# Scheduling barriers between the steps of the attention stages and the generator work interleaved with them

A Trainium2 kernel in Tile, reviewed for correctness before it was run.

## The reference

~~~python
import numpy as np
import jax
import jax.numpy as jnp
def _softmax(x, axis=-1):
    return jax.nn.softmax(x, axis=axis)
def _gelu(x):
    return jax.nn.gelu(x, approximate=True)
def _silu(x):
    return jax.nn.silu(x)
def _sigmoid(x):
    return jax.nn.sigmoid(x)
def _layernorm(x, axis=-1, eps=1e-5):
    m = jnp.mean(x, axis=axis, keepdims=True)
    v = jnp.var(x, axis=axis, keepdims=True)
    return (x - m) / jnp.sqrt(v + eps)
def _scatter_add(tgt, idx, src, axis=0):
    return tgt.at[idx].add(src)
def _segment_sum(src, seg, n):
    return jax.ops.segment_sum(src, seg, n)
kernel_name = 'mk_conv_attn_hybrid_d2_conv_nchw128_231ba3'
def setup_inputs(seed: int = 0):
    np.random.seed(seed)
    _w = jnp.asarray
    def _rec_inputs():
        import jax
        import jax.numpy as jnp
        _gk = jax.random.key(seed)
        x = -0.0005207 + 1.001 * jax.random.normal(jax.random.fold_in(_gk, 1), (4, 128, 64, 64), jnp.float32)
        return x
    x = _rec_inputs()
    def _L0_conv_setup():
        import jax, jax.numpy as jnp
        import numpy as np
        def _prelu(x, a):
            return jnp.where(x >= 0, x, a * x)
        def _conv1x1(x, w, b, a):
            y = jnp.einsum('oc,nchw->nohw', w, x) + b[None, :, None, None]
            return _prelu(y, a)
        key = jax.random.key(seed)
        ks = jax.random.split(key, 8)
        N, C, H, W = (4, 128, 64, 64)
        Cr = C // 2
        sC = 1.0 / np.sqrt(C)
        x = jax.random.normal(ks[0], (N, C, H, W), dtype=jnp.float32)
        w1 = jax.random.normal(ks[1], (Cr, C), dtype=jnp.float32) * sC
        b1 = jnp.zeros((Cr,), dtype=jnp.float32)
        a1 = jnp.asarray(0.25, dtype=jnp.float32)
        w2 = jax.random.normal(ks[2], (Cr, C), dtype=jnp.float32) * sC
        b2 = jnp.zeros((Cr,), dtype=jnp.float32)
        a2 = jnp.asarray(0.25, dtype=jnp.float32)
        wa = jax.random.normal(ks[3], (C, C), dtype=jnp.float32) * sC
        ba = jnp.zeros((C,), dtype=jnp.float32)
        aa = jnp.asarray(0.25, dtype=jnp.float32)
        return {'x': x, 'w1': w1, 'b1': b1, 'a1': a1, 'w2': w2, 'b2': b2, 'a2': a2, 'wa': wa, 'ba': ba, 'aa': aa}
    _L0_conv_all = _L0_conv_setup()
    _L0_conv_in = {k: v for k, v in _L0_conv_all.items() if k in ('w1', 'b1', 'a1', 'w2', 'b2', 'a2', 'wa', 'ba', 'aa', )}
    del _L0_conv_all
    def _L1_attn_setup():
        import jax, jax.numpy as jnp
        import numpy as np
        D = 128
        key = jax.random.key(seed)
        k0, k1, k2, k3 = jax.random.split(key, 4)
        B, S = (4, 4096)
        inp = jax.random.normal(k0, (B, S, D), dtype=jnp.float32)
        Wq = jax.random.normal(k1, (D, D), dtype=jnp.float32) * (1.0 / np.sqrt(D))
        Wk = jax.random.normal(k2, (D, D), dtype=jnp.float32) * (1.0 / np.sqrt(D))
        Wv = jax.random.normal(k3, (D, D), dtype=jnp.float32) * (1.0 / np.sqrt(D))
        return {'input': inp, 'Wq': Wq, 'Wk': Wk, 'Wv': Wv}
    _L1_attn_all = _L1_attn_setup()
    _L1_attn_in = {k: v for k, v in _L1_attn_all.items() if k in ('Wq', 'Wk', 'Wv', )}
    del _L1_attn_all
    def _L1_ffn_setup():
        import jax, jax.numpy as jnp
        import numpy as np
        B, S, D, E, H, O, K = (512, 2048, 128, 64, 512, 128, 8)
        key = jax.random.key(seed)
        k0, k1, k2, k3 = jax.random.split(key, 4)
        x = jax.random.normal(k0, (B, S, D), dtype=jnp.float32)
        gate_w = jax.random.normal(k1, (E, D), dtype=jnp.float32) * (1.0 / np.sqrt(D))
        gate_b = jnp.zeros((E,), dtype=jnp.float32)
        weight1 = jax.random.uniform(k2, (E, D + 1, H), dtype=jnp.float32, minval=-1.0, maxval=1.0) * (1.0 / np.sqrt(D + 1))
        weight2 = jax.random.uniform(k3, (E, H + 1, O), dtype=jnp.float32, minval=-1.0, maxval=1.0) * (1.0 / np.sqrt(H + 1))
        return {'x': x, 'gate_w': gate_w, 'gate_b': gate_b, 'weight1': weight1, 'weight2': weight2}
    _L1_ffn_all = _L1_ffn_setup()
    _L1_ffn_in = {k: v for k, v in _L1_ffn_all.items() if k in ('gate_w', 'gate_b', 'weight1', 'weight2', )}
    del _L1_ffn_all
    return {
        "x": x,
        "L0_conv_w1": _L0_conv_in["w1"],
        "L0_conv_b1": _L0_conv_in["b1"],
        "L0_conv_a1": _L0_conv_in["a1"],
        "L0_conv_w2": _L0_conv_in["w2"],
        "L0_conv_b2": _L0_conv_in["b2"],
        "L0_conv_a2": _L0_conv_in["a2"],
        "L0_conv_wa": _L0_conv_in["wa"],
        "L0_conv_ba": _L0_conv_in["ba"],
        "L0_conv_aa": _L0_conv_in["aa"],
        "L1_attn_Wq": _L1_attn_in["Wq"],
        "L1_attn_Wk": _L1_attn_in["Wk"],
        "L1_attn_Wv": _L1_attn_in["Wv"],
        "L1_ffn_gate_w": _L1_ffn_in["gate_w"],
        "L1_ffn_gate_b": _L1_ffn_in["gate_b"],
        "L1_ffn_weight1": _L1_ffn_in["weight1"],
        "L1_ffn_weight2": _L1_ffn_in["weight2"],
    }
def reference(x, L0_conv_w1, L0_conv_b1, L0_conv_a1, L0_conv_w2, L0_conv_b2, L0_conv_a2, L0_conv_wa, L0_conv_ba, L0_conv_aa, L1_attn_Wq, L1_attn_Wk, L1_attn_Wv, L1_ffn_gate_w, L1_ffn_gate_b, L1_ffn_weight1, L1_ffn_weight2):
    import jax
    import jax.numpy as jnp
    def _L0_conv_ref(x, w1, b1, a1, w2, b2, a2, wa, ba, aa):
        import jax, jax.numpy as jnp
        import numpy as np
        def _prelu(x, a):
            return jnp.where(x >= 0, x, a * x)
        def _conv1x1(x, w, b, a):
            y = jnp.einsum('oc,nchw->nohw', w, x) + b[None, :, None, None]
            return _prelu(y, a)
        N, C, H, W = x.shape
        HW = H * W
        e1 = _conv1x1(x, w1, b1, a1).reshape(N, -1, HW)
        e2 = _conv1x1(x, w2, b2, a2).reshape(N, -1, HW)
        asm = _conv1x1(x, wa, ba, aa).reshape(N, C, HW)
        score = jnp.einsum('nci,ncj->nij', e1, e2)
        score = jax.nn.softmax(score, axis=2)
        out = jnp.einsum('nij,ncj->nci', score, asm)
        return out.reshape(N, C, H, W)
    def _L1_attn_ref(input, Wq, Wk, Wv):
        import jax, jax.numpy as jnp
        import numpy as np
        D = 128
        q = jnp.einsum('bsd,ed->bse', input, Wq)
        k = jnp.einsum('bsd,ed->bse', input, Wk)
        v = jnp.einsum('bsd,ed->bse', input, Wv)
        scores = jnp.einsum('bqe,bke->bqk', q, k) / D
        attn = jax.nn.softmax(scores, axis=2)
        return jnp.einsum('bqk,bke->bqe', attn, v)
    def _L1_ffn_ref(x, gate_w, gate_b, weight1, weight2):
        import jax, jax.numpy as jnp
        import numpy as np
        B, S, D, E, H, O, K = (512, 2048, 128, 64, 512, 128, 8)
        Bn, Sn, Dn = x.shape
        logits = jnp.einsum('bsd,ed->bse', x, gate_w) + gate_b
        probs = jax.nn.softmax(logits, axis=1)
        vals, idx = jax.lax.top_k(probs.transpose(0, 2, 1), K)
        topv = vals.transpose(0, 2, 1)
        topi = idx.transpose(0, 2, 1)
        flat_idx = topi.reshape(Bn, K * E)
        gathered = jnp.take_along_axis(x, flat_idx[:, :, None], axis=1)
        gathered = gathered.reshape(Bn, K, E, Dn)
        pooled = jnp.einsum('bked,bke->bed', gathered, topv)
        ones = jnp.ones((E, Bn, 1), dtype=x.dtype)
        h = jnp.concatenate([pooled.transpose(1, 0, 2), ones], axis=-1)
        h = jax.nn.gelu(jnp.einsum('ebd,edh->ebh', h, weight1), approximate=False)
        h = jnp.concatenate([h, ones], axis=-1)
        out = jnp.einsum('ebh,eho->ebo', h, weight2)
        out = out.transpose(1, 0, 2)
        weighted = jnp.einsum('beo,bke->bkeo', out, topv).reshape(Bn, K * E, O)
        outputs = jnp.zeros((Bn, Sn, O), dtype=x.dtype)
        outputs = outputs.at[jnp.arange(Bn)[:, None], flat_idx].add(weighted)
        return outputs
    def _gn(v, G=32, eps=1e-5):
        B_, C_, H_, W_ = v.shape
        g = v.reshape(B_, G, C_ // G, H_, W_)
        m = jnp.mean(g, axis=(2, 3, 4), keepdims=True)
        s = jnp.var(g, axis=(2, 3, 4), keepdims=True)
        return ((g - m) / jnp.sqrt(s + eps)).reshape(v.shape)
    def _ln_c(v, eps=1e-6):
        m = jnp.mean(v, axis=1, keepdims=True)
        s = jnp.var(v, axis=1, keepdims=True)
        return (v - m) / jnp.sqrt(s + eps)
    def _ln_t(v, eps=1e-5):
        m = jnp.mean(v, axis=-1, keepdims=True)
        s = jnp.var(v, axis=-1, keepdims=True)
        return (v - m) / jnp.sqrt(s + eps)
    def _to_tokens(v):
        B_, C_, H_, W_ = v.shape
        return v.reshape(B_, C_, H_ * W_).transpose(0, 2, 1)
    def _from_tokens(t, like):
        B_, C_, H_, W_ = like.shape
        return t.transpose(0, 2, 1).reshape(B_, C_, H_, W_)
    x = x + _L0_conv_ref(_gn(x), L0_conv_w1, L0_conv_b1, L0_conv_a1, L0_conv_w2, L0_conv_b2, L0_conv_a2, L0_conv_wa, L0_conv_ba, L0_conv_aa)
    t = _to_tokens(x)
    t = t + _L1_attn_ref(_ln_t(t), L1_attn_Wq, L1_attn_Wk, L1_attn_Wv)
    t = t + _L1_ffn_ref(_ln_t(t), L1_ffn_gate_w, L1_ffn_gate_b, L1_ffn_weight1, L1_ffn_weight2)
    x = _from_tokens(t, x)
    return x
~~~

## The kernel before

This version passed the check below.

Parts that the change does not touch are left out, as marked.

~~~python
from collections import deque
from contextlib import ExitStack
import concourse.bass as bass
import concourse.tile as tile
from concourse import mybir
from concourse.masks import make_identity
from concourse._compat import with_exitstack
F32 = mybir.dt.float32
AF = mybir.ActivationFunctionType
ALU = mybir.AluOpType
AX = mybir.AxisListType
PSUM = bass.MemoryType.PSUM
P = 128
BLK = 512
GN_EPS = 1e-5
LN_EPS = 1e-5
SCORE_COLS = {0: (slice(0, P),), 1: (slice(0, P // 2), slice(P // 2, P))}
@with_exitstack
def tile_unshifted(
    ctx: ExitStack, tc: tile.TileContext, a: dict, out: bass.AP, all_sum, all_inv, top_sum, top_inv
):
    nc = tc.nc
    x = a["x"]
    B, C, S = x.shape
    E, D1, H = a["weight1"].shape
    O = a["weight2"].shape[2]
    CR = a["w12T"].shape[1] // 2
    assert C == P and D1 == P + 1 and O == P and 2 * CR == P and 2 * E == P and B == 4
    NB = S // BLK
    NJ = S // P
    SUB = BLK // P
    NP = NJ // 2
    NG = NP // 2
    NHC = H // P
    GS = C // 32
    const = ctx.enter_context(tc.tile_pool(name="const", bufs=1))
    keep = ctx.enter_context(tc.tile_pool(name="keep", bufs=1))
    small = ctx.enter_context(tc.tile_pool(name="small", bufs=2))
    dram = ctx.enter_context(tc.tile_pool(name="dram", bufs=1, space=bass.MemoryType.DRAM))
    ps_sc = ctx.enter_context(tc.tile_pool(name="ps_sc", bufs=2, space=PSUM))
    ps_av = ctx.enter_context(tc.tile_pool(name="ps_av", bufs=1, space=PSUM))
    ps_ms = ctx.enter_context(tc.tile_pool(name="ps_ms", bufs=2, space=PSUM))
    seq = ctx.enter_context(tc.tile_pool(name="seq", bufs=2))
    ends = {name: ctx.enter_context(ExitStack()) for name in ("blk", "att", "prep")}
    pools = {
        name: ends[name].enter_context(tc.tile_pool(name=name, bufs=2, side=side))
# ... lines 47 to 49 left out
    def sc_tile(name):
        return ps_sc.tile([P, 2, BLK], F32, tag="sc", name=name)
    def ms_tile(name):
        return ps_ms.tile([P, BLK], F32, tag="ms", name=name)
    def block_tile(tag, name, bufs=2):
        pool = pools[of_pool.get(tag, "blk")]
        return pool.tile([P, BLK], F32, tag=tag, name=name, bufs=bufs)
    def dram_tile(shape, name):
        return dram.tile(shape, F32, tag=name, name=name)
# ... lines 59 to 71 left out
    first_x = seq.tile([P, S], F32, tag="v", name="first_x")
# ... lines 73 to 75 left out
    def const_load(name, shape, src):
        t = const.tile(shape, F32, tag=name, name=name)
# ... lines 78 to 81 left out
    a12 = const.tile([P, 1], F32, tag="a12", name="a12")
# ... lines 83 to 93 left out
    gate_b = const.tile([P, 1], F32, tag="gate_b", name="gate_b")
    w2b = const.tile([P, O], F32, tag="w2b", name="w2b")
# ... lines 96 to 99 left out
    ident = const.tile([P, P], F32, tag="ident", name="ident")
    make_identity(nc, ident)
    ones = const.tile([P, P], F32, tag="ones", name="ones")
    nc.gpsimd.memset(ones, 1.0)
    mhalf = const.tile([P, SUB], F32, tag="mhalf", name="mhalf")
    nc.gpsimd.memset(mhalf, -0.5)
    last = const.tile([P, P], F32, tag="last", name="last")
# ... lines 107 to 111 left out
    unfold = const.tile([P, P], F32, tag="unfold", name="unfold")
    nc.gpsimd.tensor_sub(unfold, ident, last)
    avg_g = const.tile([P, P], F32, tag="avg_g", name="avg_g")
# ... lines 115 to 124 left out
    def inv_sqrt(dst, var, eps, k, name):
        v = small.tile([P, SUB], F32, tag="iv", name=f"{name}_v")
        y = small.tile([P, SUB], F32, tag="iy", name=f"{name}_y")
        z = small.tile([P, SUB], F32, tag="iz", name=f"{name}_z")
# ... lines 129 to 135 left out
    def group_norm(b, first=None):
        st = small.tile([P, NB, 6], F32, tag="gn_st", name=f"gn_st{b}")
# ... lines 138 to 145 left out
        mv = small.tile([P, 2], F32, tag="gn_mv", name=f"gn_mv{b}")
# ... lines 147 to 150 left out
        ab = const.tile([P, 2], F32, tag=f"gn{b}", name=f"gn{b}")
        nc.vector.tensor_copy(ab[:, 0:1], pm[:, 0:1])
        d = small.tile([P, 2], F32, tag="gn_d", name=f"gn_d{b}")
# ... lines 154 to 176 left out
    def conv(b, whole=None):
        kA = seq.tile([P, NP, P], F32, tag="k", name=f"e2_{b}")
        vT = seq.tile([P, NJ, C], F32, tag="v", name=f"asm{b}")
# ... lines 180 to 225 left out
    SQ = 32
# ... lines 227 to 238 left out
    def norm_tokens(src, dst, name):
        nch = dst.shape[2]
        st = small.tile([P, SUB, 6], F32, tag="ln_st", name=f"{name}_st")
        mv = small.tile([P, SUB, 2], F32, tag="ln_mv", name=f"{name}_mv")
        rs = small.tile([P, SUB], F32, tag="ln_rs", name=f"{name}_rs")
# ... lines 244 to 258 left out
    def attn_keys(b):
        kA = seq.tile([P, S], F32, tag="k", name=f"t{b}")
        vT = seq.tile([P, NJ, C], F32, tag="v", name=f"tt{b}")
# ... lines 262 to 286 left out
    HC = C // 2
    mixed = {}
    def mix_values(b):
        vT = values[b, 1]
        mixed[b] = st = seq.tile([P, NP, 3, HC], F32, tag="mixed", name=f"mixed{b}", bufs=1)
# ... lines 292 to 302 left out
    wqk = const.tile([P, P], F32, tag="wqk", name="wqk")
    wvd = const.tile([P, C + 1], F32, tag="wvd", name="wvd")
# ... lines 305 to 338 left out
    def products():
# ... lines 340 to 342 left out
        if g == 0:
            avs[b, layer, n] = ps_av.tile([P, 2, BLK], F32, tag="av", name=f"av{b}_{layer}_{n}")
# ... lines 345 to 357 left out
    HB = BLK // 2
    def mix(pt, name):
        tt = pools["att"].tile([P, 2, BLK], F32, tag="sx", name=name, bufs=4).rearrange(
# ... lines 361 to 388 left out
    def attention(b, layer):
# ... lines 390 to 392 left out
        for n in range(NB):
            q = queries[b, layer, n]
            for g in range(NG):
# ... lines 396 to 411 left out
                for i, ps in enumerate(pss):
                    pt = pools["att"].tile(
# ... lines 414 to 423 left out
                elif g == 0:
                    sums[b, n] = pools["att"].tile(
# ... lines 426 to 448 left out
        nc.tensor.matmul(pd, lhsT=ones, rhs=c1, start=True, stop=True)
        r = block_tile("inv", f"inv{nm}")
        nc.vector.reciprocal(r, pd)
        nc.gpsimd.tensor_mul(u, u, r)
        nc.gpsimd.tensor_add(all_inv, all_inv, r)
        xp = block_tile("xp", f"xp{nm}")
        nc.gpsimd.tensor_add(xp, resid.pop((b, 0, n)), u)
        yield
        turn_to_tokens(xp, block_tile("tb", f"xt{nm}"), x1T[b][n])
    def finish_attn(b, n):
        nm = f"{b}_1_{n}"
        av = avs.pop((b, 1, n))
        u, c0, c1 = (block_tile(t, f"{t}{nm}") for t in ("u", "c0", "c1"))
        sw = block_tile("sw", f"sw{nm}", 1)
        lo, hi = slice(0, HC), slice(HC, C)
        nc.scalar.copy(c0, av[:, 0, :])
        nc.scalar.copy(c1, av[:, 1, :])
        nc.scalar.copy(sw[lo, :], av[hi, 1, :])
        nc.scalar.copy(sw[hi, :], av[lo, 1, :])
        one, two = slice(0, HB), slice(HB, BLK)
        nc.vector.tensor_add(c1, c1, sw)
        nc.vector.tensor_add(u[:, two], c1[:, one], c1[:, two])
        nc.vector.tensor_add(u[:, two], u[:, two], c0[:, one])
        nc.vector.tensor_add(u[:, one], c1[:, two], c0[:, two])
        nc.vector.tensor_add(u[hi, one], u[hi, one], c0[hi, one])
        nc.vector.tensor_add(u[hi, one], u[hi, one], sw[hi, one])
        yield
        xq = resid.pop((b, 1, n)).rearrange("p (s c) -> p s c", c=C)
        xT = block_tile("inv", f"xT{nm}").rearrange("p (s c) -> p s c", c=C)
        for k, (s0, ns) in enumerate(((0, 3), (3, 1))):
            pv = ms_tile(f"pv{nm}_{k}")[:, : ns * (C + 1)].rearrange("p (s c) -> p s c", c=C + 1)
            for s in range(ns):
                for h in range(2):
                    nc.tensor.matmul(
                        pv[bass.ts(h, HC), s, :],
                        lhsT=u[:, (s0 + s) * P + h * HC : (s0 + s) * P + (h + 1) * HC], rhs=wvd,
                        start=True, stop=True,
                    )
            i = slice((b * NB + n) * SUB + s0, (b * NB + n) * SUB + s0 + ns)
            nc.vector.tensor_copy(top_sum[:, i], pv[:, :, C])
            nc.vector.reciprocal(top_inv[:, i], pv[:, :, C])
            for s in range(ns):
                nc.vector.scalar_tensor_tensor(
                    xT[:, s0 + s, :], in0=pv[:, s, :C],
                    scalar=top_inv[:, i.start + s : i.start + s + 1], in1=xq[:, s0 + s, :],
                    op0=ALU.mult, op1=ALU.add,
                )
        yield
        tb = pools["blk"].tile([P, SUB, C], F32, tag="tb", name=f"tb{nm}")
        tg = block_tile("c1", f"tg{nm}")
        if b == B - 1 and n == NB - 1:
            norm_tokens(xT, tb, f"l2_{b}_{n}")
            nc.sync.dma_start(out=tokens[b][n], in_=tb)
            xp = block_tile("xp", f"xp{nm}")
            to_channels(xT, xp, f"x2_{b}_{n}")
            nc.sync.dma_start(out=x2[b][n], in_=xp)
            yield
            to_channels(tb, tg, f"l2_{b}_{n}")
        else:
            turn_to_channels(
                xT.rearrange("p s c -> p (s c)"), block_tile("xp", f"xt{nm}"), x2[b][n]
            )
            yield
            norm_tokens(xT, tb, f"l2_{b}_{n}")
            nc.sync.dma_start(out=tokens[b][n], in_=tb)
            turn_to_channels(
                tb.rearrange("p s c -> p (s c)"), block_tile("c0", f"tt{nm}"), t2[b][n]
            )
            yield
            yield
            nc.sync.dma_start(out=tg, in_=t2[b][n])
            yield
        yield
        if n == 0:
            if b % 2 == 0:
                M[b // 2] = keep.tile([P, S], F32, tag="M", name=f"M{b // 2}")
            cand[b] = small.tile([P, NB, 8], F32, tag="cand", name=f"cand{b}")
        hs = slice((b % 2) * E, (b % 2 + 1) * E)
        pg = ms_tile(f"pg{b}_{n}")
        m = M[b // 2][hs, bass.ts(n, BLK)]
        for h in range(2):
            part = slice(h * E, (h + 1) * E)
            nc.tensor.matmul(
                pg[part, :HB], lhsT=gate, rhs=tg[:, bass.ts(h, HB)], start=True, stop=True
            )
        for h in range(2):
            part = slice(h * E, (h + 1) * E)
            nc.scalar.activation(
                m[:, bass.ts(h, HB)], pg[part, :HB], AF.Identity, bias=gate_b[part, :]
            )
        nc.vector.max(out=cand[b][hs, n, :], in_=m)
    PAD = 32
    pooled = keep.tile([P, E, B], F32, tag="pooled", name="pooled")
    twin = const.tile([P, 2, E], F32, tag="twin", name="twin")
    for h in range(2):
        nc.gpsimd.tensor_add(twin[:, h, :], ident[:, :E], ident[:, E:])
    inv_tot = keep.tile([P, B // 2], F32, tag="inv_tot", name="inv_tot")
    def load_tokens(b, tok, n):
        nc.sync.dma_start(out=tok[:, bass.ts(n, SUB), :], in_=tokens[b][n])
    def route(b, take):
        hs = slice((b % 2) * E, (b % 2 + 1) * E)
        m = M[b // 2][hs, :]
        neg = small.tile([P, 1], F32, tag="r_neg", name=f"r_neg{b}")
        tot = small.tile([P, 4], F32, tag="r_tot", name=f"r_tot{b}")
        top = small.tile([P, 8], F32, tag="r_top", name=f"r_top{b}")
        nc.vector.max(out=top[hs, :], in_=cand[b][hs].rearrange("p n k -> p (n k)"))
        nc.vector.tensor_scalar(neg[hs, :], top[hs, 0:1], -1.0, None, op0=ALU.mult)
        z = take("z")[hs, :]
        nc.vector.match_replace(
            out=z, in_to_replace=top[hs, :], in_values=m, imm_value=-3.0e38
        )
        yield
        own = take("e")
        ex = m if own is None else own[hs, :]
        quarter = [bass.ts(i, S // 4) for i in range(4)]
        for i, part in enumerate(quarter):
            nc.scalar.activation(
                ex[:, part], m[:, part], AF.Exp, bias=neg[hs, :], accum_out=tot[hs, i : i + 1]
            )
            if i % 2 == 1:
                yield
        tok = take("tok")
        for n in range(NB - 1 if b == B - 1 else 0, NB):
            load_tokens(b, tok, n)
        inv = inv_tot[hs, b // 2 : b // 2 + 1]
        nc.vector.tensor_reduce(tot[hs, 0:1], tot[hs, :], axis=AX.X, op=ALU.add)
        nc.vector.reciprocal(inv, tot[hs, 0:1])
        subtract = nc.vector.tensor_sub if b == B - 1 else nc.gpsimd.tensor_sub
        for i, part in enumerate(quarter):
            nc.scalar.activation(z[:, part], z[:, part], AF.Exp, bias=neg[hs, :])
            subtract(m[:, part], ex[:, part], z[:, part])
            if i % 2 == 1:
                yield
        p2 = ms_tile(f"inv2_{b}")
        nc.tensor.matmul(
            p2[:, 0:1], lhsT=twin[hs].rearrange("p h e -> p (h e)"), rhs=inv, start=True, stop=True
        )
        inv2 = small.tile([P, 1], F32, tag="r_inv2", name=f"inv2_{b}")
        nc.vector.tensor_copy(inv2, p2[:, 0:1])
        mT = take("mT")
        per = BLK // E
        def pool_tokens(pp, js):
            for j in js:
                nc.tensor.matmul(
                    pp[bass.ts(j % 2, E), :C], lhsT=mT[:, j, :], rhs=tok[:, j, :],
                    start=(j < 2), stop=(j >= NJ - 2),
                )
        for g in range(NJ // per):
            pm = ms_tile(f"pmt{b}_{g}")
            for s in range(per):
                nc.tensor.transpose(
                    pm[:, bass.ts(s, E)], m[:, bass.ts(g * per + s, P)], ident[hs, hs]
                )
            nc.scalar.copy(mT[:, bass.ts(g, per), :], pm.rearrange("p (s e) -> p s e", e=E))
            yield
        pp = ms_tile(f"pp{b}")
        pool_tokens(pp, range(NJ))
        if b == 1:
            nc.sync.dma_start(out=first_pair, in_=M[0])
        halves = take("halves")[:, :C]
        nc.vector.tensor_scalar(halves, pp[:, :C], inv2, None, op0=ALU.mult)
        yield
        pq = ms_tile(f"pool{b}")
        nc.tensor.matmul(pq[:, :E], lhsT=halves, rhs=twin[:, 0, :], start=True, stop=True)
        nc.vector.tensor_copy(pooled[:, :, b], pq[:, :E])
        yield
    def run(gen):
        for _ in gen:
            pass
    def step_after():
        while after:
            try:
                next(after[0])
                return
            except StopIteration:
                after.popleft()
    def idle(k):
        for _ in range(k):
            yield
    def done_after(gen):
        yield from idle(NG + 1)
        yield from gen
    def chain(*gens):
        for g in gens:
            yield from g
    def query(b, layer, n):
        return conv_query(b, n) if layer == 0 else attn_query(b, n)
    def stage(b, layer, beside, then, ahead=None, pace=(6, 3)):
        coming = iter(())
        for k in range(pace[0]):
            next(ahead or iter(()), None)
        for n, g in attention(b, layer):
            step_after()
            if g == 1:
                coming = query(b, layer, n + 1) if n + 1 < NB else then and query(*then, 0)
                coming = coming or iter(())
            next(coming, None)
            if n == 0 and ahead:
                for _ in range(pace[1]):
                    next(ahead, None)
            else:
                next(beside, None)
        run(coming)
        run(beside)
    run(group_norm(0, first_x))
    first_conv = conv(0, first_x)
    for _ in range(3):
        next(first_conv)
    run(query(0, 0, 0))
    def take_from_seq(b):
        def take(what):
            if what == "e":
                return None
            if what == "halves":
                return block_tile("c0", f"{what}{b}")
            shape, tag = {
                "z": ([P, S], "k"), "tok": ([P, NJ, C], "k"), "mT": ([P, NJ, E], "v")
            }[what]
            return seq.tile(shape, F32, tag=tag, name=f"{what}{b}")
        return take
    EG = 4
    W = {}
    def weights(g, pool, tag):
        e0 = g * EG
        W[g] = w = pool.tile([P, 2, EG * H], F32, tag=tag, name=f"w{g}")
        nc.sync.dma_start(
            out=w[:, 0, :].rearrange("d (e h) -> d e h", e=EG),
            in_=a["weight1"][e0 : e0 + EG, 0 : D1 - 1, :].rearrange("e d h -> d e h"),
        )
        nc.sync.dma_start(
            out=w[:, 1, :].rearrange("p (e c o) -> p e c o", e=EG, c=NHC),
            in_=a["weight2"][e0 : e0 + EG, 0:H, :].rearrange("e (p c) o -> p e c o", c=NHC),
        )
    def first_weights():
        yield from idle(2)
        weights(0, seq, "k")
        yield from idle(4)
        weights(1, seq, "v")
        yield
    stage(0, 0, chain(group_norm(1), conv(1), weights_qk()), (1, 0), ahead=first_conv, pace=(3, 3))
    stage(1, 0, chain(group_norm(2), attn_keys(0), mix_values(0)), (0, 1))
    stage(0, 1, chain(group_norm(3), conv(2)), (2, 0))
    stage(2, 0, chain(done_after(route(0, take_from_seq(0))), attn_keys(1), mix_values(1)), (1, 1))
    stage(1, 1, conv(3), (3, 0))
    stage(3, 0, chain(done_after(route(1, take_from_seq(1))), attn_keys(2), mix_values(2)), (2, 1))
    stage(2, 1, attn_keys(3), (3, 1))
    ends["prep"].close()
    stage(3, 1, chain(done_after(route(2, take_from_seq(2))), first_weights()), None,
          ahead=mix_values(3), pace=(2, 1))
    products()
    ends["att"].close()
    ring = ctx.enter_context(tc.tile_pool(name="ring", bufs=4, side="right", reuse_waits="tile"))
    w1b = seq.tile([E, H], F32, tag="mixed", name="w1b", bufs=1)
    nc.sync.dma_start(out=w1b, in_=a["weight1"][:, D1 - 1, :])
    last_tok = seq.tile([P, NJ, C], F32, tag="v", name=f"tok{B - 1}")
    for n in range(NB - 1):
        load_tokens(B - 1, last_tok, n)
    for g in range(2, 6):
        weights(g, ring, "w")
    while after:
        step_after()
    ends["blk"].close()
    late = ctx.enter_context(tc.tile_pool(name="late", bufs=1, reuse_waits="tile"))
    w1bT = late.tile([P, NHC, E], F32, tag="w1bT", name="w1bT")
    pw = ms_tile("pw")
    for c in range(NHC):
        nc.tensor.transpose(
            pw[:, bass.ts(c, E)], w1b.rearrange("e (p c) -> e c p", c=NHC)[:, c, :], ident[:E, :E]
        )
    nc.scalar.copy(w1bT.rearrange("p c e -> p (c e)"), pw[:, : NHC * E])
    pooledT = late.tile([P, E, PAD], F32, tag="pooledT", name="pooledT")
    nc.gpsimd.memset(pooledT, 0.0)
    def take_late(what):
        if what == "tok":
            return last_tok
        shape, pool, tag = {
            "z": ([P, S], late, "z"), "e": ([P, S], seq, "k"), "mT": ([P, NJ, E], seq, "mixed"),
            "halves": ([P, H], late, "hp"),
        }[what]
        return pool.tile(
            shape, F32, tag=tag, name=f"{what}{B - 1}", bufs=2 if tag in ("k", "v", "hp") else 1
        )
    run(route(B - 1, take_late))
    nc.vector.tensor_copy(pooledT[:, :, 0:B], pooled)
    weights(6, seq, "k")
    weights(7, late, "z")
    weights(8, seq, "v")
    for g in range(9, E // EG):
        weights(g, ring, "w")
    outT = late.tile([P, B, E], F32, tag="outT", name="outT")
    osb = seq.tile([P, E // EG, O], F32, tag="mixed", name="osb", bufs=1)
    half_g = E // EG // 2
    pht = ps_av.tile([P, 2, BLK], F32, tag="av", name="pht")
    hps, hTs, pos = {}, {}, {}
    def first_product(g):
        ph = ms_tile(f"ph{g}")
        for j in range(EG):
            nc.tensor.matmul(
                ph[bass.ts(j, PAD), :], lhsT=pooledT[:, g * EG + j, :],
                rhs=W[g][:, 0, bass.ts(j, H)], start=True, stop=True,
            )
        hps[g] = hp = late.tile([P, H], F32, tag="hp", name=f"hp{g}", bufs=2)
        nc.vector.tensor_copy(hp, ph)
    def hidden(g):
        pt, hp = pht[:, g % 2, :], hps.pop(g)
        for c in range(NHC):
            nc.tensor.transpose(
                pt[:, bass.ts(c, P)], hp.rearrange("p (q c) -> p c q", c=NHC)[:, c, :], ident
            )
        hTs[g] = hT = late.tile([P, NHC, EG, PAD], F32, tag="hT", name=f"hT{g}", bufs=2)
        nc.vector.tensor_tensor(
            hT, pt.rearrange("p (c j b) -> p c j b", c=NHC, j=EG),
            w1bT[:, :, bass.ts(g, EG)].unsqueeze(3).to_broadcast([P, NHC, EG, PAD]), op=ALU.add,
        )
        nc.scalar.activation(hT, hT, AF.Gelu)
    def second_product(g):
        half, k = divmod(g, half_g)
        if k == 0:
            pos[half] = sc_tile(f"po{half}").rearrange("p k c -> p (k c)").rearrange(
                "p (g o) -> p g o", o=O
            )
        w2 = W[g][:, 1, :].rearrange("p (e c o) -> p e c o", e=EG, c=NHC)
        hT = hTs.pop(g)
        for c in range(NHC):
            for j in range(EG):
                nc.tensor.matmul(
                    pos[half][bass.ts(j, PAD), k, :], lhsT=hT[:, c, j, :], rhs=w2[:, j, c, :],
                    start=(c == 0), stop=(c == NHC - 1),
                )
        if k == half_g - 1:
            nc.vector.tensor_copy(osb[:, bass.ts(half, half_g), :], pos[half])
    for g in range(E // EG + 2):
        if g < E // EG:
            first_product(g)
        if 0 <= g - 1 < E // EG:
            hidden(g - 1)
        if 0 <= g - 2:
            second_product(g - 2)
    for q in range(E // EG // EG):
        pt = ms_tile(f"pot{q}")
        for k in range(EG):
            nc.tensor.transpose(pt[:, bass.ts(k, P)], osb[:, q * EG + k, :], ident)
        nc.vector.tensor_copy(
            outT[:, :, bass.ts(q, EG * EG)].rearrange("p b (k j) -> p k j b", j=EG),
            pt.rearrange("p (k j b) -> p k j b", k=EG, j=EG)[:, :, :, 0:B],
        )
    M[0] = seq.tile([P, S], F32, tag="k", name="M0b")
    nc.sync.dma_start(out=M[0], in_=first_pair)
    ys = []
    for i in range(B // 2):
        for q in range(2):
            pool, tag = ((seq, "k"), (seq, "v"), (seq, "v"), (late, "z"))[2 * i + q]
            y = pool.tile([P, NB // 2, 2, BLK], F32, tag=tag, name=f"y{i}_{q}")
            ys.append(y)
            for n in range(NB // 2):
                for h in range(2):
                    nc.sync.dma_start(out=y[:, n, h, :], in_=x2[2 * i + h][q * (NB // 2) + n])
    for i in range(B // 2):
        pe = ms_tile(f"poe{i}")
        nc.tensor.transpose(
            pe[:, :O], outT[:, 2 * i : 2 * i + 2, :].rearrange("p b e -> p (b e)"), ident
        )
        oe = small.tile([P, O], F32, tag="oe", name=f"oe{i}")
        nc.vector.tensor_add(oe, pe[:, :O], w2b)
        nc.vector.tensor_scalar(oe, oe, inv_tot[:, i : i + 1], None, op0=ALU.mult)
        for n in range(NB):
            px = sc_tile(f"px{i}_{n}")
            for h in range(2):
                hs = slice(h * E, (h + 1) * E)
                nc.tensor.matmul(
                    px[:, h, :], lhsT=oe[hs, :], rhs=M[i][hs, bass.ts(n, BLK)],
                    start=True, stop=True,
                )
            y = ys[2 * i + n // (NB // 2)][:, n % (NB // 2)]
            nc.vector.tensor_add(y, y, px)
            for h in range(2):
                nc.scalar.dma_start(out=out[2 * i + h][:, bass.ts(n, BLK)], in_=y[:, h, :])
@with_exitstack
def tile_general(ctx: ExitStack, tc: tile.TileContext, a: dict, out: bass.AP):
    nc = tc.nc
    x = a["x"]
    B, C, S = x.shape
    E, D1, H = a["weight1"].shape
    O = a["weight2"].shape[2]
    CR = a["w12T"].shape[1] // 2
    assert C == P and D1 == P + 1 and O == P and 2 * CR == P and 2 * E == P
    NB = S // BLK
    NJ = S // P
    SUB = BLK // P
    NP = NJ // 2
    NHC = H // P
    const = ctx.enter_context(tc.tile_pool(name="const", bufs=1))
    keep = ctx.enter_context(tc.tile_pool(name="keep", bufs=1))
    tmp = ctx.enter_context(tc.tile_pool(name="tmp", bufs=2))
    small = ctx.enter_context(tc.tile_pool(name="small", bufs=2))
    ps_sc = ctx.enter_context(tc.tile_pool(name="ps_sc", bufs=2, space=PSUM))
    ps_av = ctx.enter_context(tc.tile_pool(name="ps_av", bufs=2, space=PSUM))
    ps_ms = ctx.enter_context(tc.tile_pool(name="ps_ms", bufs=2, space=PSUM))
    def sc_tile(name):
        return ps_sc.tile([P, 2, BLK], F32, tag="sc", name=name)
    def ms_tile(name):
        return ps_ms.tile([P, BLK], F32, tag="ms", name=name)
    X = []
    for b in range(B):
        t = keep.tile([P, S], F32, tag=f"x{b}", name=f"x{b}")
# ... lines 854 to 857 left out
    def const_load(name, shape, src):
        t = const.tile(shape, F32, tag=name, name=name)
# ... lines 860 to 869 left out
    a12 = const.tile([P, 1], F32, tag="a12", name="a12")
    gate = const.tile([P, 2, E], F32, tag="gate", name="gate")
    gate_b = const.tile([P, 1], F32, tag="gate_b", name="gate_b")
    w2b = const.tile([P, O], F32, tag="w2b", name="w2b")
# ... lines 874 to 882 left out
    ident = const.tile([P, P], F32, tag="ident", name="ident")
    make_identity(nc, ident)
    ones = const.tile([P, P], F32, tag="ones", name="ones")
    nc.gpsimd.memset(ones, 1.0)
    avg_c = const.tile([P, P], F32, tag="avg_c", name="avg_c")
    nc.gpsimd.memset(avg_c, 1.0 / C)
    eps = const.tile([P, 1], F32, tag="eps", name="eps")
    nc.gpsimd.memset(eps, LN_EPS)
    gn_eps = const.tile([P, 1], F32, tag="gn_eps", name="gn_eps")
    nc.gpsimd.memset(gn_eps, GN_EPS)
    G = 32
    GS = C // G
    avg_g = const.tile([P, P], F32, tag="avg_g", name="avg_g")
# ... lines 896 to 905 left out
    w1bT = const.tile([P, E, NHC], F32, tag="w1bT", name="w1bT")
# ... lines 907 to 912 left out
    M = [keep.tile([P, S], F32, tag=f"m{i}", name=f"m{i}") for i in range((B + 1) // 2)]
    pooledT = keep.tile([P, E, B], F32, tag="pooledT", name="pooledT")
    def group_norm(b):
        st = small.tile([P, NB, 6], F32, tag="gn_st", name=f"gn_st{b}")
        for n in range(NB):
            nc.vector.bn_stats(out=st[:, n, :], in_=X[b][:, bass.ts(n, BLK)])
        mv = small.tile([P, 2], F32, tag="gn_mv", name=f"gn_mv{b}")
# ... lines 920 to 922 left out
        ab = const.tile([P, 2], F32, tag=f"gn{b}", name=f"gn{b}")
        nc.vector.tensor_copy(ab[:, 0:1], pm[:, 0:1])
        d = small.tile([P, 2], F32, tag="gn_d", name=f"gn_d{b}")
# ... lines 926 to 931 left out
        sd = small.tile([P, 1], F32, tag="gn_sd", name=f"gn_sd{b}")
# ... lines 933 to 935 left out
    def layer_norm(b, n, name):
# ... lines 937 to 939 left out
        xc = tmp.tile([P, BLK], F32, tag="xc", name=f"{name}_xc")
        nc.vector.tensor_sub(xc, xb, pm)
        sq = tmp.tile([P, BLK], F32, tag="sq", name=f"{name}_sq")
# ... lines 943 to 945 left out
        sd = tmp.tile([P, BLK], F32, tag="sd", name=f"{name}_sd")
# ... lines 947 to 950 left out
    def attention(b, layer, qA, kA, vT, K, scale, row):
# ... lines 952 to 954 left out
        def max_unit(n, u):
            ic, jb = divmod(u, NP // SUB)
            if u == 0:
                mx[n] = small.tile([P, SUB, NP // SUB], F32, tag="mx", name=f"mx{nm}_{n}")
# ... lines 959 to 967 left out
        def shift(n):
            neg = small.tile([P, SUB], F32, tag="neg", name=f"neg{nm}_{n}")
            nc.vector.tensor_reduce(neg, mx[n], axis=AX.X, op=ALU.max, negate=True)
            pb = ms_tile(f"pb{nm}_{n}")
            for ic in range(SUB):
                dg = small.tile([P, P], F32, tag="dg", name=f"dg{nm}_{n}_{ic}")
# ... lines 974 to 977 left out
            else:
                shifts[n] = tmp.tile([P, BLK], F32, tag="mb", name=f"mb{nm}_{n}")
                nc.scalar.copy(shifts[n], pb)
        def prob_unit(n, p):
# ... lines 982 to 989 left out
            pt = tmp.tile([P, 2, BLK], F32, tag="pt", name=f"pt{nm}_{n}_{p}", bufs=3)
# ... lines 991 to 997 left out
            if p == 1:
                sums[n] = tmp.tile([P, 2, BLK], F32, tag="sacc", name=f"sacc{nm}_{n}")
# ... lines 1000 to 1002 left out
        def av_unit(n, p):
            if p == 0:
                avs[n] = ps_av.tile([P, BLK], F32, tag="av", name=f"av{nm}_{n}")
# ... lines 1006 to 1010 left out
        def finish(n):
# ... lines 1012 to 1014 left out
            r = tmp.tile([P, BLK], F32, tag="fin", name=f"fin{nm}_{n}")
# ... lines 1016 to 1039 left out
    def conv_projections(b, gn, qA, kA, vT):
        nc.vector.memset(kA[CR : CR + 1, :], 1.0)
        for n in range(NB):
            cols = bass.ts(n, BLK)
            xn = tmp.tile([P, BLK], F32, tag="xc", name=f"xn{b}_{n}")
# ... lines 1045 to 1049 left out
            y = tmp.tile([P, BLK], F32, tag="sd", name=f"ye{b}_{n}")
            t = tmp.tile([P, BLK], F32, tag="sq", name=f"te{b}_{n}")
# ... lines 1052 to 1061 left out
            y2 = tmp.tile([P, SUB, C], F32, tag="sd", name=f"ya{b}_{n}")
            t2 = tmp.tile([P, SUB, C], F32, tag="sq", name=f"ta{b}_{n}")
# ... lines 1064 to 1068 left out
    def attn_projections(b, qA, kA, vT):
        for n in range(NB):
# ... lines 1071 to 1077 left out
            pv = ps_av.tile([P, BLK], F32, tag="av", name=f"pv{b}_{n}")
# ... lines 1079 to 1085 left out
    def route(b, zt, mT, tok):
        hs = slice((b % 2) * E, (b % 2 + 1) * E)
        m = M[b // 2][hs, :]
        for n in range(NB):
            cols = bass.ts(n, BLK)
            t = layer_norm(b, n, f"ln2_{b}_{n}")
            pg = ps_av.tile([P, BLK], F32, tag="av", name=f"pg{b}_{n}")
# ... lines 1093 to 1100 left out
        neg = small.tile([P, 1], F32, tag="r_neg", name=f"r_neg{b}")
        tot = small.tile([P, 1], F32, tag="r_tot", name=f"r_tot{b}")
        top = small.tile([P, 8], F32, tag="r_top", name=f"r_top{b}")
# ... lines 1104 to 1119 left out
        pp = ps_av.tile([P, BLK], F32, tag="av", name=f"pp{b}")
# ... lines 1121 to 1126 left out
    with tc.tile_pool(name="seq", bufs=1) as seq:
        def seq_tile(tag, name):
            return seq.tile([P, S], F32, tag=tag, name=name)
# ... lines 1130 to 1144 left out
    EG = 4
    outT = keep.tile([P, B, E], F32, tag="outT", name="outT")
    with tc.tile_pool(name="wts", bufs=3) as wts:
        po = ps_av.tile([P, E * B], F32, tag="av", name="po")
        for g in range(E // EG):
            e0 = g * EG
            w1 = wts.tile([P, EG, H], F32, tag="w1", name=f"w1_{g}")
# ... lines 1152 to 1154 left out
            w2 = wts.tile([P, EG, NHC, O], F32, tag="w2", name=f"w2_{g}")
# ... lines 1156 to 1170 left out
            hb = small.tile([P, EG * NHC, B], F32, tag="hb", name=f"hb{g}")
            bias = w1bT[:, e0 : e0 + EG, :].rearrange("p e h -> p (e h)").unsqueeze(2)
            nc.vector.tensor_tensor(hb, ph4, bias.to_broadcast([P, EG * NHC, B]), op=ALU.add)
            hT = small.tile([P, EG * NHC, B], F32, tag="hT", name=f"hT{g}")
# ... lines 1175 to 1186 left out
        for i in range((B + 1) // 2):
# ... lines 1188 to 1191 left out
            oe = small.tile([P, O], F32, tag="oe", name=f"oe{i}")
            nc.vector.tensor_add(oe, pe[:, :O], w2b)
            for h in range(2):
                b = 2 * i + h
                hs = slice(h * E, (h + 1) * E)
                for n in range(0, NB, 2):
# ... lines 1198 to 1204 left out
                    y = tmp.tile([P, 2 * BLK], F32, tag="pt", name=f"y{b}_{n}", bufs=3)
                    nc.vector.tensor_add(y, X[b][:, cols], px.rearrange("p k c -> p (k c)"))
                    nc.sync.dma_start(out=out[b][:, cols], in_=y)
SAFE_SUM = 1e30
SAFE_INV = 1e25
SAFE_RATIO = 256.0
@with_exitstack
def tile_conv_attn_hybrid(ctx: ExitStack, tc: tile.TileContext, a: dict, out: bass.AP):
    nc = tc.nc
    guard = ctx.enter_context(tc.tile_pool(name="guard", bufs=1))
    all_sum = guard.tile([P, BLK], F32, tag="all_sum", name="all_sum")
    all_inv = guard.tile([P, BLK], F32, tag="all_inv", name="all_inv")
    nc.gpsimd.memset(all_sum, 0.0)
    nc.gpsimd.memset(all_inv, 0.0)
    top_sum = guard.tile([P, P], F32, tag="top_sum", name="top_sum")
    top_inv = guard.tile([P, P], F32, tag="top_inv", name="top_inv")
# ... lines 1221 to 1223 left out
    ok = guard.tile([P, 4], F32, tag="ok", name="ok")
# ... lines 1225 to 1234 left out
    both = guard.tile([P, 1], F32, tag="both", name="both")
# ... lines 1236 to 1238 left out
    ones = guard.tile([P, 1], F32, tag="ones_g", name="ones_g")
    nc.gpsimd.memset(ones, 1.0)
    count = guard.tile([1, 1], mybir.dt.int32, tag="count", name="count")
    with tc.tile_pool(name="ps_g", bufs=1, space=PSUM) as ps_g:
        pc = ps_g.tile([1, 1], F32, tag="pc", name="pc")
# ... lines 1244 to 1248 left out
def kernel(**inputs):
# ... lines 1250 to 1273 left out
    for name, v in laid.items():
        v = np.ascontiguousarray(v)
        arrays[f"in_{name}_dram"] = v
        args[name] = nc.dram_tensor(
            f"in_{name}_dram", v.shape, mybir.dt.from_np(v.dtype), kind="ExternalInput"
        ).ap()
    out = nc.dram_tensor("out_dram", (n, c, h * w), F32, kind="ExternalOutput").ap()
# ... lines 1281 to 1285 left out
~~~

## The change

The `stage` loop interleaves one attention step with one piece of deferred finishing work and one piece of side work (convolution, key preparation, routing). The change ends every such step with `tc.no_sync_barrier()`, so the Tile scheduler keeps the steps in the order the code lays out and does not move work from one step into another. The barrier adds no semaphore wait between engines. The arithmetic and the buffers stay as they were.

~~~diff
--- before.py
+++ after.py
@@ -647,8 +647,9 @@
                 for _ in range(pace[1]):
                     next(ahead, None)
             else:
                 next(beside, None)
+            tc.no_sync_barrier()
         run(coming)
         run(beside)
     run(group_norm(0, first_x))
     first_conv = conv(0, first_x)
~~~

## The check

The check is the build for the chip, then a run in the instruction-level simulator with its race detector on. The run must end, and the outputs must be finite and agree with the reference within bounds. The ways it can end:

A. it passes
B. a data race: two accesses to the same memory (SBUF, PSUM or DRAM) that nothing orders, a PSUM bank conflict among them
C. a semaphore race: a wait that different increments can meet, or an increment or clear that is not ordered with a wait and can change what the wait sees
D. deadlock or hang: instructions wait on each other for ever, whether the build finds the cycle, the simulator stops, or the run times out
E. NaN or inf turns up in an output or on the way
F. wrong values: finite, but they differ from the reference by more than the check allows
G. a read of memory that was never written or still holds another tile's data, or an access out of bounds
H. the build refuses the kernel: no space, an operand or instruction that the hardware rules do not allow, or a check of the builder such as low-precision accumulation
I. the chip stops the program with an error

## The review, before the run

The change touches no operand, shape, dtype or arithmetic. Its whole effect is on order: work of one step must be placed before work of the next. The risk is a tile whose first write comes before the barrier while its slot is freed only by work after it. Before the change, the scheduler could hold that first write back and let later ready work go ahead.

**Step counts.** S = 4096 gives NB = 8, NJ = 32, NP = 16, NG = 8. A stage is 64 steps and now has 64 barriers.

**PSUM `av`, one buffer.** The next block's first product must follow the previous block's evacuation. `finish_attn` copies `av` in its first piece. It takes eight calls in all, the eighth ending in `StopIteration`, which matches NG = 8. The queue should therefore not lag by a block. Part of `products` is not shown, so this stays a small doubt.

**`mixed`, one buffer.** `stage(3, 1, ..., ahead=mix_values(3), pace=(2, 1))` starts `mixed3` before the last pending product of (2, 1). Both fall before the first barrier of the new stage if one group is pending, so they can still be swapped. A deeper pending queue would break this.

**`seq` tag `v`.** During (2, 0), `asm2` is live and `tt0` is finished with, so `mT0` has a slot. `tt1` follows the end of the route. This is safe in program order.

**`seq` tag `k`, two buffers.** This place deserves the least trust. Allocations run e2_0, e2_1, t0, e2_2, z0, tok0, t1.
- In `stage(2, 0, ...)`, `e2_2` holds the keys of `attention(2, 0)` and stays live to the last of the 64 steps.
- `t0` ended with stage (0, 1), so `z0` takes its slot. Both slots are then full.
- `take_from_seq` puts both `"z"` and `"tok"` on tag `k`, so `tok0` can only have the slot of `z0`.

Route's program order, after `idle(NG + 1)` has used nine steps:
- Step 10: `match_replace` writes `z`.
- Steps 11 and 12: the four `AF.Exp` quarters of `m`.
- Step 13: `tok = take("tok")`, then `load_tokens(b, tok, n)` makes the first write of `tok0`. Quarters 0 and 1 of `z` are then read by the second `AF.Exp` and `subtract`, and `if i % 2 == 1: yield` ends the step.
- Step 14: quarters 2 and 3 of `z` are read, which are its last accesses.

The new line stands between steps 13 and 14. The loads of `tok0` must be placed before the barrier, but their slot is freed only by the last `subtract` on `z0`, after the barrier. That `subtract` cannot be placed until the loads are. `e2_2` cannot help, since its release lies some fifty steps further on. The two wait on each other and slot allocation cannot proceed.

Without the barrier the loads simply waited while steps 13 and 14 went on. Routes 1 and 2, in stages (3, 0) and (3, 1), have the same shape with `e2_3` and `t3` as the live keys. Route 3 runs outside `stage` and has `last_tok` already, so it is not affected.

The one way out is a barrier that only keeps order within each engine. The loads are on `nc.sync`, while the reads of `z` are on ScalarE and GpSimd, so they could then pass each other. A barrier over the whole schedule is the more natural reading.

**Other classes.** Tile still generates every semaphore, so races are unlikely. Values are unchanged if the build completes. No new memory is allocated. A missing method or a refusal over open pools is a small chance.

Chances: A 0.16, B 0.01, C 0.01, D 0.75, E 0.01, F 0.01, G 0.01, H 0.03, I 0.01.

Forecast: D

## The result

The version deadlocked.

~~~text
DeadlockException: Deadlock detected!
Tile tok0_7909 (needed by I-7910, InstDMACopy from kernel.py::547) is waiting for a slot of tag 'k' of pool 'seq' (bufs=2); all of that tag's slots are held by e2_2_4631, z0_7834.
If the tiles on a line above must be live at the same time, raise bufs= for their tag or give some of them another tag.
  line 1282, in kernel: with tile.TileContext(nc) as tc:
~~~

## The repair

A later version passed the same check. Against the failing version:

~~~diff
--- before.py
+++ after.py
@@ -561,30 +561,30 @@
         own = take("e")
         ex = m if own is None else own[hs, :]
         quarter = [bass.ts(i, S // 4) for i in range(4)]
         for i, part in enumerate(quarter):
             nc.scalar.activation(
                 ex[:, part], m[:, part], AF.Exp, bias=neg[hs, :], accum_out=tot[hs, i : i + 1]
             )
             if i % 2 == 1:
                 yield
-        tok = take("tok")
-        for n in range(NB - 1 if b == B - 1 else 0, NB):
-            load_tokens(b, tok, n)
         inv = inv_tot[hs, b // 2 : b // 2 + 1]
         nc.vector.tensor_reduce(tot[hs, 0:1], tot[hs, :], axis=AX.X, op=ALU.add)
         nc.vector.reciprocal(inv, tot[hs, 0:1])
         subtract = nc.vector.tensor_sub if b == B - 1 else nc.gpsimd.tensor_sub
         for i, part in enumerate(quarter):
             nc.scalar.activation(z[:, part], z[:, part], AF.Exp, bias=neg[hs, :])
             subtract(m[:, part], ex[:, part], z[:, part])
             if i % 2 == 1:
                 yield
+        tok = take("tok")
+        for n in range(NB - 1 if b == B - 1 else 0, NB):
+            load_tokens(b, tok, n)
         p2 = ms_tile(f"inv2_{b}")
         nc.tensor.matmul(
             p2[:, 0:1], lhsT=twin[hs].rearrange("p h e -> p (h e)"), rhs=inv, start=True, stop=True
         )
         inv2 = small.tile([P, 1], F32, tag="r_inv2", name=f"inv2_{b}")
         nc.vector.tensor_copy(inv2, p2[:, 0:1])
         mT = take("mT")
         per = BLK // E
         def pool_tokens(pp, js):
~~~

## Which parts matter

Each of these was run through the same check:

- only the part of the repair at lines 582 to 582 (from `p2 = ms_tile(f"inv2_{b}")`) of the failing version: deadlocked, as before

## Why

**The fault.** The added line `tc.no_sync_barrier()` closes every step of the `stage` loop. `route` has one pair of tiles whose handover of a slot straddles such a step.

In `stage(2, 0, chain(done_after(route(0, take_from_seq(0))), ...), (1, 1))`, tag `k` of pool `seq` has two slots.
- `e2_2` is the key tile made by `conv(2)`. It serves `attention(2, 0)` for the whole stage.
- `z0` is the tile that `route(0, ...)` takes with `take("z")`.
- `tok0` is on tag `k` as well: `take_from_seq` maps `"tok"` to `([P, NJ, C], "k")`.

`tok0` can therefore be written only once `z0` or `e2_2` is released.

**Code order.** `stage` advances the route once per step. `done_after` spends `NG + 1` = 9 of those steps idle.
- Step 10: `match_replace` writes `z0`.
- Steps 11 and 12: the first quarter loop takes the exponentials of `m`.
- Step 13: `tok = take("tok")` and the `load_tokens` loop come first (the waiter). Quarters 0 and 1 of the second loop follow.
- After step 13: the barrier.
- Step 14: quarters 2 and 3 read `z0` for the last time (the holder).

The loads stand before the barrier and need a slot. `z0` frees its slot only after its last `subtract`, which stands behind the barrier. The barrier cannot be passed until the loads are placed. `e2_2` is also still needed in later steps, behind the same barrier. Nothing can move, and the message lists exactly these three: `tok0_7909` waiting, with the slots "held by e2_2_4631, z0_7834".

The `route` lines stood in the same order in the version that passed. There the scheduler could leave the loads waiting and place the remaining work on `z0` ahead of them. The barrier took that freedom away.

**The repair.** It moves `tok = take("tok")` and its `load_tokens` loop below the second quarter loop. The last `yield` of that loop ends step 14, so the loads now fall in step 15. Every access to `z0` then comes before the barrier that ends step 14, and the slot can be freed before the loads need it.

The removal of the early lines is needed. The run with only the part at line 582 "deadlocked, as before": adding the loads at the later place leaves the early `take("tok")` in its old position. The removal alone was not run; it would leave `tok` without a value for `pool_tokens`, so the two parts belong together.

This is a cure, because code order now agrees with slot order. The barrier stays, and `tok` is still loaded before `pool_tokens` uses it.

The move also changes the last batch. There `take_late` returns `last_tok`, which already exists, and the route runs outside `stage`. That effect has nothing to do with this fault.

**Not settled.**
- The message names only the route of batch 0. By the code, `route(1, ...)` and `route(2, ...)` have the same shape, but no run shows either deadlocking.
- How the barrier is built is not shown. The loads are on `nc.sync`, while the reads of `z0` are on ScalarE and GpSimd. The result fits a barrier that orders the schedule across engines.
- A third buffer for tag `k`, or another tag for `tok`, as the message proposes, is not run. Whether the space is there is not shown.

## On a chip

Nothing reaches a chip: the exception is raised during the build, traced to `with tile.TileContext(nc) as tc:`, so no program comes out to run. This rests on the tool message; what a chip would do with such an order is not shown.

## The review in hindsight

The review was right in both letter and cause. The deciding step was to list the tag `k` allocations in order and see that "`tok0` can only have the slot of `z0`". It then counted the route's yields until the new line fell "between steps 13 and 14". The message names the same waiter and the same two holders.

It also named what could have saved the kernel, a barrier that keeps order only within each engine, and judged that the less natural reading. The printed code does not define the barrier, so leaving some chance to A was fair.

The claim that routes 1 and 2 have the same shape follows from the code, but the message does not test it. Nothing in the result contradicts the argument about tag `k`.

## What to carry to other kernels

When a scheduling barrier is added to a Tile kernel, list for each tag the tiles in order of first write. Check that, in code order, no such barrier stands between the first write of a tile needing a reused slot and a later last access to the tile that gives it up. Code that relied on the scheduler to run later work first can pass without the barrier and deadlock with it. In generators that are interleaved step by step, a `yield` at which the loop ends its step becomes such a boundary, so an early prefetch should not stand in an earlier step than the last use of the buffer it replaces, unless it has a slot of its own.
